# A change to a kernel

A Trainium2 kernel in raw Bass. Each change is traced through the code before it is run; then its result is given, and at the end why.

## The inputs

The reference program's inputs, by name, type and shape:

~~~text
x: float32 [16, 512, 128]
adj: float32 [16, 512, 512]
L0_gnn_eps: float32 [1]
L0_gnn_W1: float32 [128, 256]
L0_gnn_b1: float32 [256]
L0_gnn_W2: float32 [256, 128]
L0_gnn_b2: float32 [128]
L1_gnn_w_se: float32 [3, 128]
L1_gnn_b_se: float32 [3]
L1_gnn_conv1_w: float32 [128, 128, 1]
L1_gnn_bn1_g: float32 [128]
L1_gnn_bn1_b: float32 [128]
L1_gnn_bn1_m: float32 [128]
L1_gnn_bn1_v: float32 [128]
L1_gnn_conv2_w: float32 [128, 128, 17]
L1_gnn_bn2_g: float32 [128]
L1_gnn_bn2_b: float32 [128]
L1_gnn_bn2_m: float32 [128]
L1_gnn_bn2_v: float32 [128]
L1_gnn_w_msg: float32 [128, 128]
L1_gnn_b_msg: float32 [128]
L1_gnn_w_ih: float32 [384, 256]
L1_gnn_b_ih: float32 [384]
L1_gnn_w_hh: float32 [384, 128]
L1_gnn_b_hh: float32 [384]
L2_gnn_W: float32 [128, 128]
L2_gnn_a1: float32 [128]
L2_gnn_a2: float32 [128]
L2_gnn_g1: float32 [512]
L2_gnn_b1: float32 [512]
L2_gnn_g2: float32 [512]
L2_gnn_b2: float32 [512]
L2_gnn_g3: float32 [128]
L2_gnn_b3: float32 [128]
L3_gnn_W_w: float32 [128, 128]
L3_gnn_W_b: float32 [128]
L3_gnn_a_w: float32 [256]
L3_gnn_a_b: float32 [1]
~~~

## The kernel

This version passes the check below. Parts that the changes do not touch are left out, as marked.

~~~python
from contextlib import ExitStack
import numpy as np
import concourse.bass as bass
from concourse import mybir
P = 128
ALU = mybir.AluOpType
ACT = mybir.ActivationFunctionType
AX = mybir.AxisListType
F32 = mybir.dt.float32
F32R = mybir.dt.float32r
I32 = mybir.dt.int32
LN_EPS = 1e-5
SLOPE = 0.2
RSQRT_MAGIC = float(0x5F3759DF)
RSQRT_STEPS = 11
STAT_STEPS = 4 + 1 + 4 + 3
ROOT_STEPS = 12
COLS = ["b1_0", "b1_1", "bn1_v", "bn2_v", "bn1_g", "bn2_g", "bn1_m", "bn2_m", "bn1_b", "bn2_b",
        "b_ih_r", "b_ih_z", "b_ih_n", "b_hh_r", "b_hh_z", "b_hh_n", "g3", "b3", "a1", "a2", "l3_a1", "l3_a2", "W_b",
        "g1_0", "g1_1", "g1_2", "g1_3", "be1_0", "be1_1", "be1_2", "be1_3",
        "g2_0", "g2_1", "g2_2", "g2_3", "be2_0", "be2_1", "be2_2", "be2_3"]
CI = {n: i for i, n in enumerate(COLS)}
ROWS = ["b2", "b_msg", "W_b"]
RI = {n: i for i, n in enumerate(ROWS)}
class Steps:
    def __init__(self, eng, sem, b, per_batch):
        self.eng, self.sem, self.base, self.per, self.k = eng, sem, b * per_batch, per_batch, 0
    def did(self, ins):
        ins.then_inc(self.sem, 1)
        self.k += 1
    def wait(self):
        self.eng.wait_ge(self.sem, self.base + self.k)
    def end(self):
        assert self.k == self.per, (self.k, self.per)
class NormTiles:
    def __init__(self, bn, mv, v, y, h, a):
        self.bn, self.mv, self.v, self.y, self.h, self.a = bn, mv, v, y, h, a
# ... lines 38 to 43 left out
        st.did(eng.scalar_tensor_tensor(out=tmp, in0=y, scalar=-0.5, in1=y, op0=ALU.mult, op1=ALU.mult))
# ... lines 45 to 47 left out
        st.did(eng.scalar_tensor_tensor(out=y, in0=tmp, scalar=1.5, in1=y, op0=ALU.add, op1=ALU.mult))
    st.wait()
def norm_stats(eng, st, src, t):
    for c in range(4):
        st.did(eng.bn_stats(t.bn[:, c, :], src[:, c, :]))
    st.wait()
    st.did(eng.memset(t.v[:, 0:1], 0.0))
    for c in range(4):
        st.did(eng.bn_aggr(t.mv[:, c, :], t.bn[:, c, :]))
    st.wait()
    st.did(eng.tensor_scalar(t.v[:, :], t.mv[:, :, 1], LN_EPS, None, ALU.add))
    st.wait()
    st.did(eng.tensor_scalar(t.y[:, :].bitcast(I32), t.v[:, :].bitcast(I32), -0.5, RSQRT_MAGIC, ALU.mult, ALU.add))
    st.did(eng.tensor_scalar(t.h[:, :], t.v[:, :], -0.5, None, ALU.mult))
    st.end()
def norm_root(pool, st, t, c15):
    for i in range(3):
        if i:
            st.wait()
        st.did(pool.tensor_tensor(t.a[:, :], t.y[:, :], t.y[:, :], ALU.mult))
        st.wait()
        st.did(pool.tensor_tensor(t.a[:, :], t.a[:, :], t.h[:, :], ALU.mult))
        st.wait()
        st.did(pool.tensor_tensor(t.a[:, :], t.a[:, :], c15[:, :], ALU.add))
        st.wait()
        st.did(pool.tensor_tensor(t.y[:, :], t.y[:, :], t.a[:, :], ALU.mult))
    st.end()
def norm_apply(eng, sem, dst, src, t):
    for c in range(4):
        eng.tensor_scalar(dst[:, c, :], src[:, c, :], t.mv[:, c, 0:1], t.y[:, c:c + 1],
                          ALU.subtract, ALU.mult).then_inc(sem, 1)
def build(nc, x_tok, x_fm, adj_t, w1, w2, cols, rows, scal, masks, w_se, conv1, conv2, w_msg, w_ih, w_hh,
          l2_w, l2_wt, l3_w, l3_wt, ident_in, out):
    B, N, D = x_tok.shape
    C = N // P
    TAPS = conv2.shape[1]
    PAD = TAPS // 2
    BN = B * N
    with ExitStack() as ctx:
        def sb(name, shape, dt=F32):
            return ctx.enter_context(nc.sbuf_tensor(name, shape, dt))
        def sem(name):
            return ctx.enter_context(nc.semaphore(name))
        x2_dram = nc.dram_tensor("x2_dram", (B, P, C * D), F32).ap()
        wh_dram = nc.dram_tensor("wh_dram", (B, P, C * D), F32).ap()
        hp_dram = nc.dram_tensor("hp_dram", (B, P, N), F32).ap()
        ei_dram = nc.dram_tensor("ei_dram", (B, 1, N), F32).ap()
        bank = [ctx.enter_context(nc.psum_tensor(f"bank{i}", [P, 512], F32)) for i in range(8)]
        def tok(t):
            return t[:, :].rearrange("p (c d) -> p c d", c=C)
        def pair(name, shape):
            return tmp.enter_context(nc.sbuf_tensor(name + "_hi", shape, F32R)), \
                tmp.enter_context(nc.sbuf_tensor(name + "_lo", shape, F32R))
        with ExitStack() as tmp:
# ... lines 102 to 106 left out
            w2s = tmp.enter_context(nc.sbuf_tensor("w2s", [P, 2, D], F32))
            wmsg = tmp.enter_context(nc.sbuf_tensor("wmsg", [P, D], F32))
        WSLOTS = 4
        RING = B - WSLOTS
        def adj_slot(b):
            return (b + RING - WSLOTS) % RING + WSLOTS
        adj = sb("adj", [P, B, C, N])
# ... lines 114 to 120 left out
        PTs = [sb(f"PT{i}", [P, N]) for i in range(C)]
        ebc = [sb(f"ebc{i}", [P, N]) for i in range(2)]
        outk_ = sb("outk", [P, C, D])
        st2_ = sb("st2", [P, C, B, 6])
        ET = sb("ET", [B * C, P])
# ... lines 126 to 130 left out
        row = sb("row", [P, len(ROWS), D])
# ... lines 132 to 135 left out
        l3wt = sb("l3wt", [P, D])
        ident = sb("ident", [P, P])
        ones = sb("ones", [P, P])
# ... lines 139 to 146 left out
        v34 = sb("v34", [P, 2])
# ... lines 148 to 154 left out
        yk = sb("yk", [P, C, D])
        x1T = sb("x1T", [P, 2, N])
        zero = sb("zero", [P, 1])
        gate = sb("gate", [P, 1])
        msg = sb("msg", [P, C, D])
        AT = sb("AT", [P, C, N])
# ... lines 161 to 166 left out
        whk = sb("whk", [P, C, D])
        E12 = sb("E12", [P, B, C, 2])
        c15 = sb("c15", [P, C])
        def norm_tiles(name):
            return NormTiles(bn=sb(name + "_bn", [P, C, 6]), mv=sb(name + "_mv", [P, C, 2]),
                             v=sb(name + "_v", [P, C]), y=sb(name + "_y", [P, C]),
                             h=sb(name + "_h", [P, C]), a=sb(name + "_a", [P, C]))
        na = norm_tiles("na")
        nb = norm_tiles("nb")
# ... lines 176 to 204 left out
        LT = AT
        hpT = nT
        diag = tzT
        SE = slice(64, P)
# ... lines 209 to 213 left out
        s_pre = sem("s_pre")
# ... lines 215 to 224 left out
        s_st = {n: sem(f"s_stat{n}") for n in (1, 2, 3, 4)}
        s_rt = {n: sem(f"s_root{n}") for n in (1, 2, 3, 4)}
# ... lines 227 to 267 left out
        DIST = [6, 7, 1, 2]
        STAT3 = 1 + RSQRT_STEPS + 4
        STAT1 = 22 + RSQRT_STEPS
        PB = [4, 5, 6, 4]
        PA = [yk[:].rearrange("p c d -> p (c d)"), x2k[:].rearrange("p c d -> p (c d)"), x1T[:, 0, :], x1T[:, 1, :]]
        block = ctx.enter_context(nc.Block())
        N_WLOAD = 17
        PRE_STEPS = 7 + 3 + RSQRT_STEPS + 4
        GATES = 4
        S_STEPS = 7
        def iterations(eng, iteration):
            iteration(0, 0, True, False)
            with eng.Fori(0, (B - 2) // 2) as i:
                iteration(i * 2 + 1, 1, False, False)
                iteration(i * 2 + 2, 0, False, False)
            iteration(B - 1, 1, False, True)
        s_ET = sem("s_ET")
        s_ETc = sem("s_ETc")
        s_eist = sem("s_eist")
        s_mbp = sem("s_mbp")
# ... lines 288 to 312 left out
        s_x2l = sem("s_x2l")
# ... lines 314 to 316 left out
        s_y3 = sem("s_y3")
        s_ln3 = sem("s_ln3")
        s_x3t = sem("s_x3t")
        s_x3T = sem("s_x3T")
        s_h3 = sem("s_h3")
        s_hb = sem("s_hb")
        s_ef = sem("s_ef")
        s_efx = sem("s_efx")
        s_g = sem("s_g")
        s_num = sem("s_num")
        s_den = sem("s_den")
        s_numc = sem("s_numc")
        s_denc = sem("s_denc")
        s_nt = sem("s_nt")
        s_dt = sem("s_dt")
        s_wr = sem("s_wr")
        s_y4 = sem("s_y4")
        s_ln4 = sem("s_ln4")
        s_out = sem("s_out")
        s_on = sem("s_on")
        hT, x2l, elT, pT4, eT4, y3 = xT, xk, hidT[:, 0, :], hidT[:, 1, :], zT[:, 0, :], yk
        x3T = x1T[:, 0, :]
        hB = msg
        gB = whk
        numT = x1T[:, 1, :]
        fx = sb("fx", [P, 2, 2, C])
        fw = sb("fw", [P, 3, C])
        denr = PTs[0]
        y4 = AT[:, 1, :].rearrange("p (c d) -> p c d", c=C)
        outk = outk_[:, :, :]
        x3k = [x2k, AT[:, 2, :].rearrange("p (c d) -> p c d", c=C)]
        def raw(at, n):
            return adj[:, WSLOTS:WSLOTS + 2].rearrange("p s c n -> p (s c n)")[:, at:at + n]
        SPLITS = ((w1p, 0), (conv1p, 2 * D), (whhp, 3 * D), (wihp, 6 * D), (conv2p, 12 * D))
        def flat_of(t):
            return t[:, :] if len(t.shape) == 2 else t[:, :, :].rearrange("p a b -> p (a b)")
        def hi_size(t):
            return int(np.prod(t.shape[1:]))
        @block.sync
        def _(sp):
# ... lines 357 to 366 left out
            def load_adj(b):
                sp.dma_start(adj[:, adj_slot(b)], adj_t[b].rearrange("(c p) i -> p c i", p=P)).then_inc(s_adj, 16)
            def load_x(b):
                sp.dma_start(xk[:], x_tok[b].rearrange("(c p) d -> p c d", p=P)).then_inc(s_x, 16)
                sp.dma_start(xT[:], x_fm[b]).then_inc(s_x, 16)
# ... lines 372 to 376 left out
            def store_x2(b):
                sp.wait_ge(s_ln2, C * (b + 1))
                sp.dma_start(x2_dram[b], x2k[:].rearrange("p c d -> p (c d)")).then_inc(s_x2st, 16)
            def store_wh(b):
                sp.wait_ge(s_whk, b + 1)
                sp.dma_start(wh_dram[b], whk[:].rearrange("p c d -> p (c d)")).then_inc(s_whst, 16)
# ... lines 383 to 403 left out
            def load_ebc(b, p, s):
                sp.dma_start(ebc[p][:], ei_dram[b].broadcast_to((P, N))).then_inc(s, 16)
# ... lines 406 to 419 left out
            def load_ebc_again(b, p):
                sp.wait_ge(s_lC, C * (b - 1))
                sp.wait_ge(s_ebcC, 16 * b)
                load_ebc(b, p, s_ebcC)
            load_ebc_again(2, 0)
            def third(t, p, more):
                if more > 1:
                    load_ebc_again(t + 3, 1 - p)
                sp.wait_ge(s_hpe, t + 1)
                sp.dma_start(hp_dram[t], hpT[:]).then_inc(s_hpst, 16)
                if more > 0:
                    sp.dma_start(whk[:].rearrange("p c d -> p (c d)"), wh_dram[t + 1]).then_inc(s_whl, 16)
# ... lines 432 to 438 left out
            sp.wait_ge(s_hpst, 16 * B)
            def load_h(b):
                if not (isinstance(b, int) and b == 0):
                    sp.wait_ge(s_elu, 3 * b)
                sp.dma_start(hT[:], hp_dram[b]).then_inc(s_hl, 16)
            def load_x2(b):
                if not (isinstance(b, int) and b == 0):
                    sp.wait_ge(s_y3, b)
                sp.dma_start(x2l[:].rearrange("p c d -> p (c d)"), x2_dram[b]).then_inc(s_x2l, 16)
            def fourth(t, ahead):
                if ahead > 1:
                    load_x2(t + 2)
                if ahead > 2:
                    load_h(t + 3)
                sp.wait_ge(s_ln4, C * (t + 1))
                sp.dma_start(out[t].rearrange("(c p) d -> p c d", p=P), outk).then_inc(s_out, 16)
            for b in range(3):
                load_h(b)
                if b < 2:
                    load_x2(b)
            with sp.Fori(0, B - 3) as t:
                fourth(t, 3)
            for t in range(B - 3, B):
                fourth(t, B - 1 - t)
            sp.wait_ge(s_out, 16 * B)
        @block.gpsimd
        def _(pool):
            pool.wait_ge(s_w, 16 * N_WLOAD)
            pool.wait_ge(s_pre, PRE_STEPS)
            def make_xb(b):
                pool.wait_ge(s_x, 32 * (b + 1))
                pool.wait_ge(s_agg, b + 1)
                pool.tensor_tensor(xk[:], xk[:], row[:, RI["b2"]:RI["b2"] + 1, :].broadcast_to((P, C, D)),
                                   ALU.add).then_inc(s_xb, 1)
            def x1_low(b, p):
                pool.wait_ge(s_x1T, 2 * (b + 1))
                pool.tensor_tensor(x1p[p][1][:], x1T[:, p, :], x1p[p][0][:].bitcast(F32),
                                   ALU.subtract).then_inc(s_x1l, 1)
            def c1_low(b):
                pool.wait_ge(s_c1T, 2 * (b + 1))
                pool.tensor_tensor(c1p[1][:, PAD:PAD + N], c1T[:], c1p[0][:, PAD:PAD + N].bitcast(F32),
                                   ALU.subtract).then_inc(s_c1l, 1)
            def relu_msg(b):
                pool.wait_ge(s_msgb, b + 1)
                pool.tensor_tensor(gate[:], zero[:], zero[:], ALU.add)
                pool.tensor_scalar(msg[:], msg[:], 0.0, None, ALU.max).then_inc(s_msgr, 1)
            def root(n, b, tiles):
                pool.wait_ge(s_st[n], STAT_STEPS * (b + 1))
                norm_root(pool, Steps(pool, s_rt[n], b, ROOT_STEPS), tiles, c15)
            def iteration(t, p, first, last):
                c1_low(t)
                relu_msg(t)
                if not last:
                    make_xb(t + 1)
                if not first:
                    root(2, t - 1, nb)
                if not last:
                    root(1, t + 1, na)
                    x1_low(t + 1, 1 - p)
# ... lines 498 to 514 left out
            with pool.Fori(1, B) as t:
                scores(t)
            def elu_sum(b):
                pool.wait_ge(s_elu, 3 * (b + 1))
                if not (isinstance(b, int) and b == 0):
                    pool.wait_ge(s_et, b)
                pool.tensor_tensor(elT, eT4, pT4, ALU.add).then_inc(s_el, 1)
            def fourth(t, p, first, last):
                if not last:
                    root(3, t + 1, na)
                    if not (isinstance(t, int) and t == B - 2):
                        elu_sum(t + 2)
                root(4, t, nb)
            elu_sum(0)
            root(3, 0, na)
            elu_sum(1)
            fourth(0, 0, True, False)
            with pool.Fori(1, B - 2) as t:
                fourth(t, 0, False, False)
            fourth(B - 2, 0, False, False)
            fourth(B - 1, 1, False, True)
        @block.scalar
        def _(act):
            act.wait_ge(s_w, 16 * N_WLOAD)
            act.wait_ge(s_pre, PRE_STEPS)
            def hidden(b):
                for h in range(2):
                    act.wait_ge(s_hid, 2 * b + h + 1)
                    if not (isinstance(b, int) and b == 0):
                        act.wait_ge(s_y, b)
                    act.activation(hidT[:, h, :], bank[3 + h][:], ACT.Relu,
                                   bias=col[:, CI["b1_0"] + h:CI["b1_0"] + h + 1]).then_inc(s_hidr, 1)
            def x1_t(b, p, old):
                act.wait_ge(s_x1t, b + 1)
                if old:
                    act.wait_ge(s_gru, 6 * (b - 1))
                act.copy(x1p[p][0][:], bank[3][:]).then_inc(s_x1T, 1)
                act.copy(x1T[:, p, :], bank[3][:]).then_inc(s_x1T, 1)
            def x2_t(b):
                act.wait_ge(s_x2t, b + 1)
                if not (isinstance(b, int) and b == 0):
                    act.wait_ge(s_e, b)
                act.copy(x2T[:], bank[5][:]).then_inc(s_x2T, 1)
            def iteration(t, p, first, last):
                act.wait_ge(s_s, t + 1)
                if not first:
                    act.wait_ge(s_slr, S_STEPS * t)
                act.activation(Sx[SE, :], bank[1][SE, :], ACT.Identity, bias=mask[SE, 0:1]).then_inc(s_srow, 1)
                act.wait_ge(s_c1, t + 1)
                if not first:
                    act.wait_ge(s_cv, t)
                act.activation(c1p[0][:, PAD:PAD + N], bank[2][:], ACT.Relu, bias=bnbi[:, 0:1],
                               scale=bnsc[:, 0:1]).then_inc(s_c1T, 1)
                act.activation(c1T[:], bank[2][:], ACT.Relu, bias=bnbi[:, 0:1],
                               scale=bnsc[:, 0:1]).then_inc(s_c1T, 1)
                for c in range(C):
                    act.wait_ge(s_dist, C * t + c + 1)
                    if not first:
                        act.wait_ge(s_nmp, t)
                    act.activation(AT[:, c, :], bank[DIST[c]][:], ACT.Exp).then_inc(s_exp, 1)
                if not last:
                    hidden(t + 1)
                if not first:
                    x2_t(t - 1)
                act.wait_ge(s_cvx, t + 1)
                if not first:
                    act.wait_ge(s_gate, GATES * t)
                act.activation(xcp[0][:], xcT[:], ACT.Relu, bias=bnbi[:, 1:2]).then_inc(s_xc, 1)
                act.activation(xcT[:], xcT[:], ACT.Relu, bias=bnbi[:, 1:2]).then_inc(s_xc, 1)
                act.wait_ge(s_nmp, t + 1)
                act.copy(xnp_[0][:], bank[2][:]).then_inc(s_xn, 1)
                if not last:
                    x1_t(t + 1, 1 - p, not first)
                act.wait_ge(s_gate, GATES * t + 1)
                if not first:
                    act.wait_ge(s_tv, t)
                act.activation(ghT[:], bank[7][:], ACT.Identity,
                               bias=col[:, CI["b_hh_n"]:CI["b_hh_n"] + 1]).then_inc(s_gh, 1)
                act.wait_ge(s_gate, GATES * t + 2)
                act.wait_ge(s_xcl, t + 1)
                act.activation(trT[:], bank[4][:], ACT.Tanh, bias=half_b[:, 0:1], scale=0.5).then_inc(s_tr, 1)
                act.wait_ge(s_gate, GATES * t + 3)
                act.activation(tzT[:], bank[5][:], ACT.Tanh, bias=half_b[:, 1:2], scale=0.5).then_inc(s_tz, 1)
                act.wait_ge(s_gru, 6 * t + 2)
                act.activation(nT[:], nT[:], ACT.Tanh,
                               bias=col[:, CI["b_ih_n"]:CI["b_ih_n"] + 1]).then_inc(s_n, 1)
# ... lines 601 to 606 left out
            def normed(b, p, c, s):
                act.activation(LT[:, c, :], ebc[p][:], ACT.Identity, bias=tt1[:, b, c:c + 1],
                               scale=s1[:, c:c + 1]).then_inc(s, 1)
            act.wait_ge(s_ps, STAT1)
            def stats_tiles(b, p, first):
                act.wait_ge(s_ebc, 16 * (b + 1))
                for c in range(C):
                    if not first:
                        act.wait_ge(s_bB, C * (b - 1) + c + 1)
                    normed(b, p, c, s_lB)
# ... lines 617 to 621 left out
            def normed_all(b, p):
                act.wait_ge(s_ebcC, 16 * (b + 1))
                for c in range(C):
                    if not (isinstance(b, int) and b == 0):
                        act.wait_ge(s_z, C * (b - 1) + c + 1)
                    normed(b, p, c, s_lC)
            def product_out(t):
                act.wait_ge(s_hp, t + 1)
                if not (isinstance(t, int) and t == 0):
                    act.wait_ge(s_hpst, 16 * t)
                    act.wait_ge(s_hps, t)
                act.copy(hpT[:], bank[7][:]).then_inc(s_hpe, 1)
# ... lines 634 to 655 left out
            act.wait_ge(s_st3, STAT3)
            def elu(b):
                act.wait_ge(s_hl, 16 * (b + 1))
                if not (isinstance(b, int) and b == 0):
                    act.wait_ge(s_el, b)
                act.activation(pT4, hT[:], ACT.Relu, bias=a3[:, 1:2], scale=a3[:, 0:1]).then_inc(s_elu, 1)
                act.activation(eT4, hT[:], ACT.Relu, bias=a3[:, 3:4], scale=a3[:, 2:3]).then_inc(s_elu, 1)
                act.wait_ge(s_elu, 3 * b + 2)
                act.activation(eT4, eT4, ACT.Exp, scale=-1.0).then_inc(s_elu, 1)
            def head(b, first):
                act.wait_ge(s_x3t, b + 1)
                if not first:
                    act.wait_ge(s_h3, b)
                act.copy(x3T, bank[1][:]).then_inc(s_x3T, 1)
            def head_e(b, p, old):
                act.wait_ge(s_h3, b + 1)
                if old:
                    act.wait_ge(s_y4, C * (b - 1))
                ef = bank[7][:, 0:2 * C].rearrange("p (c k) -> p c k", c=C)
                for k in range(2):
                    act.activation(fx[:, p, k, :], ef[:, :, k], ACT.Exp, bias=ec[:, k:k + 1]).then_inc(s_efx, 1)
            def fourth(t, p, first, last):
                if not last and not (isinstance(t, int) and t == B - 2):
                    elu(t + 2)
                act.wait_ge(s_num, t + 1)
                if not first:
                    act.wait_ge(s_nt, t)
                act.copy(numT, bank[3][:]).then_inc(s_numc, 1)
                act.wait_ge(s_den, t + 1)
                if not first:
                    act.wait_ge(s_dt, t)
                act.copy(denr[0:1, :], bank[4][0:1, :]).then_inc(s_denc, 1)
                if not last:
                    head(t + 1, False)
                if not last:
                    head_e(t + 1, 1 - p, not first)
            elu(0)
            head(0, True)
            head_e(0, 0, False)
            elu(1)
            fourth(0, 0, True, False)
            with act.Fori(0, (B - 4) // 2) as i:
                fourth(i * 2 + 1, 1, False, False)
                fourth(i * 2 + 2, 0, False, False)
            fourth(B - 3, 1, False, False)
            fourth(B - 2, 0, False, False)
            fourth(B - 1, 1, False, True)
        @block.vector
        def _(dve):
            pre = Steps(dve, s_pre, 0, PRE_STEPS)
            pre.did(dve.memset(ones[:], 1.0))
            pre.did(dve.memset(zero[:], 0.0))
            pre.did(dve.memset(c15[:], 1.5))
            for h in c1p:
                pre.did(dve.memset(h[:, 0:PAD].bitcast(F32), 0.0))
                pre.did(dve.memset(h[:, PAD + N:].bitcast(F32), 0.0))
            dve.wait_ge(s_w, 16 * N_WLOAD)
            pre.wait()
            pre.did(dve.tensor_scalar(eps1[:], sc[:, 0:1], 1.0, None, ALU.add))
            pre.did(dve.tensor_scalar(AT[:, 0, 0:P], ones[:], col[:, CI["W_b"]:CI["W_b"] + 1], None, ALU.mult))
# ... lines 716 to 718 left out
            pre.did(dve.tensor_tensor(bnsc[:], bnr[:], col[:, CI["bn1_g"]:CI["bn1_g"] + 2], ALU.mult))
            pre.wait()
            pre.did(dve.tensor_tensor(bnt[:], bnsc[:], col[:, CI["bn1_m"]:CI["bn1_m"] + 2], ALU.mult))
            pre.wait()
# ... lines 723 to 760 left out
            def finish_x1(b):
                dve.wait_ge(s_rt[1], ROOT_STEPS * (b + 1))
                norm_apply(dve, s_ln1, yk, yk, na)
            def make_x2(b):
                dve.wait_ge(s_tv, b + 1)
                norm_stats(dve, Steps(dve, s_st[2], b, STAT_STEPS), tok(bank[5]), nb)
            def finish_x2(b):
                dve.wait_ge(s_rt[2], ROOT_STEPS * (b + 1))
                if not (isinstance(b, int) and b == 0):
                    dve.wait_ge(s_x2st, 16 * b)
                    dve.wait_ge(s_x2t, b)
                norm_apply(dve, s_ln2, x2k, tok(bank[5]), nb)
# ... lines 773 to 904 left out
            def leaky(b, c, made, done):
                dve.wait_ge(made, C * b + c + 1)
                dve.scalar_tensor_tensor(out=LT[:, c, :], in0=LT[:, c, :], scalar=SLOPE, in1=LT[:, c, :],
                                         op0=ALU.mult, op1=ALU.max).then_inc(done, 1)
# ... lines 909 to 927 left out
            def row_max(t, c, first):
                dve.wait_ge(s_zt, C * t + c + 1)
                if not first:
                    dve.wait_ge(s_ex, C * t)
                dve.tensor_reduce(nmax[:, c:c + 1], bank[c][:], AX.X, ALU.max, negate=True).then_inc(s_mx, 1)
            def row_diag(t, c):
                dve.wait_ge(s_ex, C * t + c + 1)
                dve.reciprocal(rrec[:, c:c + 1], rsum[:, c:c + 1]).then_inc(s_rr, 1)
                dve.wait_ge(s_rr, C * t + c + 1)
                dve.tensor_scalar(diag[:, c * P:(c + 1) * P], ident[:], rrec[:, c:c + 1], None,
                                  ALU.mult).then_inc(s_dg, 1)
            def masked(t, c):
                dve.wait_ge(s_pt, C * t + c + 1)
                dve.tensor_tensor(PA[c], bank[PB[c]][:], adj[:, t, c, :], ALU.mult).then_inc(s_pa, 1)
            def third_stats(t):
                dve.wait_ge(s_hpe, t + 1)
                dve.bn_stats(st3[:, t, :], hpT[:]).then_inc(s_hps, 1)
# ... lines 945 to 985 left out
            s3.did(dve.tensor_scalar(a3[:, 2:4], a3[:, 0:2], -1.0, None, ALU.mult))
            s3.end()
            def head(b):
                dve.wait_ge(s_et, b + 1)
                dve.wait_ge(s_x2l, 16 * (b + 1))
                dve.scalar_tensor_tensor(out=y3[:], in0=tok(bank[0]), scalar=-1.0, in1=x2l[:], op0=ALU.add,
                                         op1=ALU.add).then_inc(s_y3, 1)
                dve.wait_ge(s_y3, b + 1)
                norm_stats(dve, Steps(dve, s_st[3], b, STAT_STEPS), y3, na)
            def head_x3(b, p):
                dve.wait_ge(s_rt[3], ROOT_STEPS * (b + 1))
                norm_apply(dve, s_ln3, x3k[p], y3, na)
            def head_g(b, p, first):
                dve.wait_ge(s_h3, b + 1)
                dve.tensor_tensor(hB[:], tok(bank[2]), row[:, RI["W_b"]:RI["W_b"] + 1, :].broadcast_to((P, C, D)),
                                  ALU.add).then_inc(s_hb, 1)
                dve.wait_ge(s_hb, b + 1)
                dve.wait_ge(s_efx, 2 * (b + 1))
                if not first:
                    dve.wait_ge(s_num, b)
                for c in range(C):
                    dve.tensor_scalar(gB[:, c, :], hB[:, c, :], fx[:, p, 1, c:c + 1], None, ALU.mult).then_inc(s_g, 1)
            def tail(t, p):
                dve.wait_ge(s_dt, t + 1)
                dve.tensor_tensor(fw[:, 0, :], bank[6][:, 0:C], fx[:, p, 0, :], ALU.mult).then_inc(s_wr, 1)
                dve.wait_ge(s_wr, 3 * t + 1)
                dve.reciprocal(fw[:, 1, :], fw[:, 0, :]).then_inc(s_wr, 1)
                dve.wait_ge(s_wr, 3 * t + 2)
                dve.tensor_tensor(fw[:, 2, :], fw[:, 1, :], fx[:, p, 0, :], ALU.mult).then_inc(s_wr, 1)
                dve.wait_ge(s_wr, 3 * t + 3)
                dve.wait_ge(s_nt, t + 1)
                for c in range(C):
                    dve.scalar_tensor_tensor(out=y4[:, c, :], in0=tok(bank[5])[:, c, :], scalar=fw[:, 2, c:c + 1],
                                             in1=x3k[p][:, c, :], op0=ALU.mult, op1=ALU.add).then_inc(s_y4, 1)
                dve.wait_ge(s_y4, C * (t + 1))
                norm_stats(dve, Steps(dve, s_st[4], t, STAT_STEPS), y4, nb)
            def tail_out(t, first):
                dve.wait_ge(s_rt[4], ROOT_STEPS * (t + 1))
                if not first:
                    dve.wait_ge(s_out, 16 * t)
                norm_apply(dve, s_ln4, outk, y4, nb)
            def fourth(t, p, first, last):
                if not last:
                    head(t + 1)
                if not first:
                    tail_out(t - 1, isinstance(t, int) and t == 1)
                if not last:
                    head_x3(t + 1, 1 - p)
                tail(t, p)
                if not last:
                    head_g(t + 1, 1 - p, False)
            head(0)
            head_x3(0, 0)
            head_g(0, 0, True)
            fourth(0, 0, True, False)
            fourth(1, 1, False, False)
            with dve.Fori(0, (B - 4) // 2) as i:
                fourth(i * 2 + 2, 0, False, False)
                fourth(i * 2 + 3, 1, False, False)
            fourth(B - 2, 0, False, False)
            fourth(B - 1, 1, False, True)
            tail_out(B - 1, False)
        @block.tensor
        def _(pe):
            def mm(out_, w, x, start, stop):
                return pe.matmul(out_, w, x, start=start, stop=stop)
            def mm3(out_, w, x, start, stop):
                pe.matmul(out_, w[0], x[0], start=start, stop=False)
                pe.matmul(out_, w[0], x[1], start=False, stop=False)
                return pe.matmul(out_, w[1], x[0], start=False, stop=stop)
            def turn4(dst, src):
                for c in range(C):
                    ins = pe.transpose(dst[:, c * P:(c + 1) * P], src[:, c * P:(c + 1) * P], ident[:])
                return ins
            def flat(t):
                return t[:].rearrange("p c d -> p (c d)")
            pe.wait_ge(s_w, 16 * N_WLOAD)
            pe.wait_ge(s_pre, 7 + 2)
            a34 = col[:, CI["l3_a1"]:CI["l3_a1"] + 2]
            mm(bank[7][:, 0:2], l2w[:], col[:, CI["a1"]:CI["a1"] + 2], True, True)
            mm(bank[7][:, 2:4], l3w[:], a34, True, True)
            mm(bank[7][:, 4:6], AT[:, 0, 0:P], a34, True, True).then_inc(s_prep, 1)
            pe.wait_ge(s_pre, PRE_STEPS)
            pe.wait_ge(s_half, 4)
            def aggregate(b):
                pe.wait_ge(s_adj, 16 * (b + 1))
                pe.wait_ge(s_x, 32 * (b + 1))
                for c in range(C):
                    ins = mm(bank[4][:], xk[:, c, :], adj[:, adj_slot(b), c, :], c == 0, c == C - 1)
                ins.then_inc(s_agg, 1)
# ... lines 1076 to 1091 left out
            def turn_x1(b):
                pe.wait_ge(s_ln1, C * (b + 1))
                turn4(bank[3], flat(yk)).then_inc(s_x1t, 1)
            def turn_v(b):
                pe.wait_ge(s_gru, 6 * (b + 1))
                turn4(bank[5], vT).then_inc(s_tv, 1)
            def turn_x2(b):
                pe.wait_ge(s_ln2, C * (b + 1))
                turn4(bank[5], flat(x2k)).then_inc(s_x2t, 1)
# ... lines 1101 to 1133 left out
                def conv(k0, k1):
                    for k in range(k0, k1):
                        ins = mm3(bank[0][:], [w[:, k, :] for w in conv2p], [x[:, k:k + N] for x in c1p],
                                  k == 0, k == TAPS - 1)
                    return ins
# ... lines 1139 to 1171 left out
                def gate_part(g, w, x, start, stop):
                    gs = slice(g * D, (g + 1) * D)
                    return mm3(bank[4 + g][:], [v[:, gs] for v in w], x, start, stop)
# ... lines 1175 to 1232 left out
            third_product(B - 1, False)
            def head_turn(b, first):
                pe.wait_ge(s_el, b + 1)
                if not first:
                    pe.wait_ge(s_y3, b)
                turn4(bank[0], elT).then_inc(s_et, 1)
            def head_turn_x3(b, p):
                pe.wait_ge(s_ln3, C * (b + 1))
                turn4(bank[1], x3k[p][:, :, :].rearrange("p c d -> p (c d)")).then_inc(s_x3t, 1)
            def head_h(b, first):
                pe.wait_ge(s_x3T, b + 1)
                if not first:
                    pe.wait_ge(s_hb, b)
                    pe.wait_ge(s_efx, 2 * b)
                for c in range(C):
                    pe.matmul(bank[7][:, 2 * c:2 * c + 2], x3T[:, c * P:(c + 1) * P], v34[:], start=True, stop=True)
                    ins = mm(bank[2][:, c * D:(c + 1) * D], x3T[:, c * P:(c + 1) * P], l3wt[:], True, True)
                ins.then_inc(s_h3, 1)
            def tail_num(t, first):
                pe.wait_ge(s_g, C * (t + 1))
                if not first:
                    pe.wait_ge(s_denc, t)
                    pe.wait_ge(s_numc, t)
                for c in range(C):
                    ins = mm(bank[3][:], gB[:, c, :], adj[:, t, c, :], c == 0, c == C - 1)
                ins.then_inc(s_num, 1)
            def tail_den(t, p):
                for c in range(C):
                    ins = mm(bank[4][0:1, :], fx[:, p, 1, c:c + 1], adj[:, t, c, :], c == 0, c == C - 1)
                ins.then_inc(s_den, 1)
            def tail_turn(t, first):
                pe.wait_ge(s_numc, t + 1)
                if not first:
                    pe.wait_ge(s_y4, C * t)
                turn4(bank[5], numT).then_inc(s_nt, 1)
                pe.wait_ge(s_denc, t + 1)
                for c in range(C):
                    ins = mm(bank[6][:, c:c + 1], denr[0:1, c * P:(c + 1) * P], ones[0:1, 0:1], True, True)
                ins.then_inc(s_dt, 1)
            def fourth(t, p, first, last):
                if not last:
                    head_turn(t + 1, False)
                tail_num(t, first)
                tail_den(t, p)
                tail_turn(t, first)
                if not last:
                    head_turn_x3(t + 1, 1 - p)
                if not last:
                    head_h(t + 1, False)
            head_turn(0, True)
            head_turn_x3(0, 0)
            head_h(0, True)
            iterations(pe, fourth)
def s_columns(w_se):
    out = np.zeros((w_se.shape[1], 64), w_se.dtype)
    for block in (0, 32):
        for m in range(12):
            out[:, block + m] = w_se[m % 3]
    return out
def distance_rows(b_se, factors):
    out = np.zeros((64, 7), b_se.dtype)
    for block in (0, 32):
        for m in range(12):
            out[block + m, 0] = b_se[m % 3]
    out[:, 1:] = factors
    return out
def kernel(**inputs):
# ... lines 1300 to 1309 left out
    B, N, D = a["x"].shape
    def parts(v, n):
        return [v[i * P:(i + 1) * P] for i in range(n)]
# ... lines 1313 to 1339 left out
    args = [nc.dram_tensor(k, v.shape, mybir.dt.from_np(v.dtype), kind="ExternalInput").ap()
            for k, v in arrays.items()]
    out = nc.dram_tensor("out", (B, N, D), F32, kind="ExternalOutput").ap()
# ... lines 1343 to 1346 left out
~~~

## The check

Each version is built for the chip and then run in the instruction-level simulator with its race detector on. The run must end, and the outputs must be finite and agree with the reference within bounds. A version can fail by a data race, a semaphore race, a deadlock, NaN or inf, wrong values, a read of memory that it has not written, or a refusal by the build. The simulator fills memory that was never written with NaN and refuses most reads of bytes that still belong to an earlier tile.

## Change 1, to the kernel above

~~~diff
--- before.py
+++ after.py
@@ -71,6 +71,11 @@
         st.did(pool.tensor_tensor(t.a[:, :], t.a[:, :], c15[:, :], ALU.add))
         st.wait()
         st.did(pool.tensor_tensor(t.y[:, :], t.y[:, :], t.a[:, :], ALU.mult))
+def norm_shift(pool, st, t, zero):
+    st.wait()
+    st.did(pool.tensor_tensor(t.a[:, :], t.mv[:, :, 0], t.y[:, :], ALU.mult))
+    st.wait()
+    st.did(pool.tensor_tensor(t.h[:, :], zero[:, :], t.a[:, :], ALU.subtract))
     st.end()
 def norm_apply(eng, sem, dst, src, t):
     for c in range(4):
@@ -167,6 +172,7 @@
         whk = sb("whk", [P, C, D])
         E12 = sb("E12", [P, B, C, 2])
         c15 = sb("c15", [P, C])
+        zero4 = sb("zero4", [P, C])
         def norm_tiles(name):
             return NormTiles(bn=sb(name + "_bn", [P, C, 6]), mv=sb(name + "_mv", [P, C, 2]),
                              v=sb(name + "_v", [P, C]), y=sb(name + "_y", [P, C]),
@@ -272,7 +278,7 @@
         PA = [yk[:].rearrange("p c d -> p (c d)"), x2k[:].rearrange("p c d -> p (c d)"), x1T[:, 0, :], x1T[:, 1, :]]
         block = ctx.enter_context(nc.Block())
         N_WLOAD = 17
-        PRE_STEPS = 7 + 3 + RSQRT_STEPS + 4
+        PRE_STEPS = 8 + 3 + RSQRT_STEPS + 4
         GATES = 4
         S_STEPS = 7
         def iterations(eng, iteration):
@@ -281,6 +287,14 @@
                 iteration(i * 2 + 1, 1, False, False)
                 iteration(i * 2 + 2, 0, False, False)
             iteration(B - 1, 1, False, True)
+        def last_layer(eng, iteration):
+            iteration(0, 0, 0, 3)
+            iteration(1, 1, 1, 3)
+            with eng.Fori(0, (B - 6) // 2) as i:
+                iteration(i * 2 + 2, 0, 2, 3)
+                iteration(i * 2 + 3, 1, 2, 3)
+            for t in range(B - 4, B):
+                iteration(t, t % 2, 2, B - 1 - t)
         s_ET = sem("s_ET")
         s_ETc = sem("s_ETc")
         s_eist = sem("s_eist")
@@ -319,14 +333,12 @@
         s_x3t = sem("s_x3t")
         s_x3T = sem("s_x3T")
         s_h3 = sem("s_h3")
-        s_hb = sem("s_hb")
-        s_ef = sem("s_ef")
+        s_e3 = sem("s_e3")
         s_efx = sem("s_efx")
         s_g = sem("s_g")
         s_num = sem("s_num")
         s_den = sem("s_den")
         s_numc = sem("s_numc")
-        s_denc = sem("s_denc")
         s_nt = sem("s_nt")
         s_dt = sem("s_dt")
         s_wr = sem("s_wr")
@@ -336,12 +348,11 @@
         s_on = sem("s_on")
         hT, x2l, elT, pT4, eT4, y3 = xT, xk, hidT[:, 0, :], hidT[:, 1, :], zT[:, 0, :], yk
         x3T = x1T[:, 0, :]
-        hB = msg
+        den = msg[:].rearrange("p c d -> p (c d)")
         gB = whk
         numT = x1T[:, 1, :]
         fx = sb("fx", [P, 2, 2, C])
         fw = sb("fw", [P, 3, C])
-        denr = PTs[0]
         y4 = AT[:, 1, :].rearrange("p (c d) -> p c d", c=C)
         outk = outk_[:, :, :]
         x3k = [x2k, AT[:, 2, :].rearrange("p (c d) -> p c d", c=C)]
@@ -445,21 +456,22 @@
                 if not (isinstance(b, int) and b == 0):
                     sp.wait_ge(s_y3, b)
                 sp.dma_start(x2l[:].rearrange("p c d -> p (c d)"), x2_dram[b]).then_inc(s_x2l, 16)
-            def fourth(t, ahead):
-                if ahead > 1:
-                    load_x2(t + 2)
-                if ahead > 2:
-                    load_h(t + 3)
-                sp.wait_ge(s_ln4, C * (t + 1))
-                sp.dma_start(out[t].rearrange("(c p) d -> p c d", p=P), outk).then_inc(s_out, 16)
+            def fourth(t, p, age, left):
+                if left > 2:
+                    load_x2(t + 3)
+                    if not isinstance(t, int) or t + 4 < B:
+                        load_h(t + 4)
+                if age:
+                    store_out(t - 1)
+            def store_out(b):
+                sp.wait_ge(s_ln4, C * (b + 1))
+                sp.dma_start(out[b].rearrange("(c p) d -> p c d", p=P), outk).then_inc(s_out, 16)
             for b in range(3):
                 load_h(b)
-                if b < 2:
-                    load_x2(b)
-            with sp.Fori(0, B - 3) as t:
-                fourth(t, 3)
-            for t in range(B - 3, B):
-                fourth(t, B - 1 - t)
+                load_x2(b)
+            load_h(3)
+            last_layer(sp, fourth)
+            store_out(B - 1)
             sp.wait_ge(s_out, 16 * B)
         @block.gpsimd
         def _(pool):
@@ -484,7 +496,14 @@
                 pool.tensor_scalar(msg[:], msg[:], 0.0, None, ALU.max).then_inc(s_msgr, 1)
             def root(n, b, tiles):
                 pool.wait_ge(s_st[n], STAT_STEPS * (b + 1))
-                norm_root(pool, Steps(pool, s_rt[n], b, ROOT_STEPS), tiles, c15)
+                st = Steps(pool, s_rt[n], b, ROOT_STEPS)
+                norm_root(pool, st, tiles, c15)
+                st.end()
+            def root_shift(b):
+                pool.wait_ge(s_st[4], STAT_STEPS * (b + 1))
+                st = Steps(pool, s_rt[4], b, ROOT_STEPS + 2)
+                norm_root(pool, st, nb, c15)
+                norm_shift(pool, st, nb, zero4)
             def iteration(t, p, first, last):
                 c1_low(t)
                 relu_msg(t)
@@ -519,20 +538,20 @@
                 if not (isinstance(b, int) and b == 0):
                     pool.wait_ge(s_et, b)
                 pool.tensor_tensor(elT, eT4, pT4, ALU.add).then_inc(s_el, 1)
-            def fourth(t, p, first, last):
-                if not last:
-                    root(3, t + 1, na)
-                    if not (isinstance(t, int) and t == B - 2):
-                        elu_sum(t + 2)
-                root(4, t, nb)
+            def fourth(t, p, age, left):
+                if age:
+                    root_shift(t - 1)
+                if left > 1:
+                    root(3, t + 2, na)
+                if left > 2:
+                    elu_sum(t + 3)
             elu_sum(0)
             root(3, 0, na)
             elu_sum(1)
-            fourth(0, 0, True, False)
-            with pool.Fori(1, B - 2) as t:
-                fourth(t, 0, False, False)
-            fourth(B - 2, 0, False, False)
-            fourth(B - 1, 1, False, True)
+            root(3, 1, na)
+            elu_sum(2)
+            last_layer(pool, fourth)
+            root_shift(B - 1)
         @block.scalar
         def _(act):
             act.wait_ge(s_w, 16 * N_WLOAD)
@@ -662,50 +681,63 @@
                 act.activation(eT4, hT[:], ACT.Relu, bias=a3[:, 3:4], scale=a3[:, 2:3]).then_inc(s_elu, 1)
                 act.wait_ge(s_elu, 3 * b + 2)
                 act.activation(eT4, eT4, ACT.Exp, scale=-1.0).then_inc(s_elu, 1)
-            def head(b, first):
+            def copy_x3(b):
                 act.wait_ge(s_x3t, b + 1)
-                if not first:
+                if not (isinstance(b, int) and b == 0):
                     act.wait_ge(s_h3, b)
                 act.copy(x3T, bank[1][:]).then_inc(s_x3T, 1)
             def head_e(b, p, old):
-                act.wait_ge(s_h3, b + 1)
+                act.wait_ge(s_e3, b + 1)
                 if old:
                     act.wait_ge(s_y4, C * (b - 1))
                 ef = bank[7][:, 0:2 * C].rearrange("p (c k) -> p c k", c=C)
                 for k in range(2):
                     act.activation(fx[:, p, k, :], ef[:, :, k], ACT.Exp, bias=ec[:, k:k + 1]).then_inc(s_efx, 1)
-            def fourth(t, p, first, last):
-                if not last and not (isinstance(t, int) and t == B - 2):
-                    elu(t + 2)
+            def weigh(b, p):
+                act.wait_ge(s_h3, b + 1)
+                act.wait_ge(s_efx, 2 * (b + 1))
+                if not (isinstance(b, int) and b == 0):
+                    act.wait_ge(s_num, b)
+                for c in range(C):
+                    act.activation(gB[:, c, :], tok(bank[2])[:, c, :], ACT.Copy,
+                                   scale=fx[:, p, 1, c:c + 1]).then_inc(s_g, 1)
+            def norm4(b, age):
+                act.wait_ge(s_rt[4], (ROOT_STEPS + 2) * (b + 1))
+                if age:
+                    act.wait_ge(s_out, 16 * b)
+                for c in range(C):
+                    act.activation(outk[:, c, :], y4[:, c, :], ACT.Identity, bias=nb.h[:, c:c + 1],
+                                   scale=nb.y[:, c:c + 1]).then_inc(s_ln4, 1)
+            def fourth(t, p, age, left):
+                if left > 0:
+                    copy_x3(t + 1)
+                if left > 2:
+                    elu(t + 3)
+                if left > 0:
+                    head_e(t + 1, 1 - p, age)
                 act.wait_ge(s_num, t + 1)
-                if not first:
+                if age:
                     act.wait_ge(s_nt, t)
                 act.copy(numT, bank[3][:]).then_inc(s_numc, 1)
-                act.wait_ge(s_den, t + 1)
-                if not first:
-                    act.wait_ge(s_dt, t)
-                act.copy(denr[0:1, :], bank[4][0:1, :]).then_inc(s_denc, 1)
-                if not last:
-                    head(t + 1, False)
-                if not last:
-                    head_e(t + 1, 1 - p, not first)
+                if age:
+                    norm4(t - 1, age > 1)
+                if left > 0:
+                    weigh(t + 1, 1 - p)
             elu(0)
-            head(0, True)
+            elu(1)
+            elu(2)
+            copy_x3(0)
             head_e(0, 0, False)
-            elu(1)
-            fourth(0, 0, True, False)
-            with act.Fori(0, (B - 4) // 2) as i:
-                fourth(i * 2 + 1, 1, False, False)
-                fourth(i * 2 + 2, 0, False, False)
-            fourth(B - 3, 1, False, False)
-            fourth(B - 2, 0, False, False)
-            fourth(B - 1, 1, False, True)
+            weigh(0, 0)
+            last_layer(act, fourth)
+            norm4(B - 1, True)
         @block.vector
         def _(dve):
             pre = Steps(dve, s_pre, 0, PRE_STEPS)
             pre.did(dve.memset(ones[:], 1.0))
             pre.did(dve.memset(zero[:], 0.0))
             pre.did(dve.memset(c15[:], 1.5))
+            pre.did(dve.memset(zero4[:], 0.0))
             for h in c1p:
                 pre.did(dve.memset(h[:, 0:PAD].bitcast(F32), 0.0))
                 pre.did(dve.memset(h[:, PAD + N:].bitcast(F32), 0.0))
@@ -986,6 +1018,8 @@
             s3.did(dve.tensor_scalar(a3[:, 2:4], a3[:, 0:2], -1.0, None, ALU.mult))
             s3.end()
             def head(b):
+                if not (isinstance(b, int) and b == 0):
+                    dve.wait_ge(s_ln3, C * b)
                 dve.wait_ge(s_et, b + 1)
                 dve.wait_ge(s_x2l, 16 * (b + 1))
                 dve.scalar_tensor_tensor(out=y3[:], in0=tok(bank[0]), scalar=-1.0, in1=x2l[:], op0=ALU.add,
@@ -995,56 +1029,51 @@
             def head_x3(b, p):
                 dve.wait_ge(s_rt[3], ROOT_STEPS * (b + 1))
                 norm_apply(dve, s_ln3, x3k[p], y3, na)
-            def head_g(b, p, first):
-                dve.wait_ge(s_h3, b + 1)
-                dve.tensor_tensor(hB[:], tok(bank[2]), row[:, RI["W_b"]:RI["W_b"] + 1, :].broadcast_to((P, C, D)),
-                                  ALU.add).then_inc(s_hb, 1)
-                dve.wait_ge(s_hb, b + 1)
+            def denominator(b, p):
                 dve.wait_ge(s_efx, 2 * (b + 1))
-                if not first:
-                    dve.wait_ge(s_num, b)
-                for c in range(C):
-                    dve.tensor_scalar(gB[:, c, :], hB[:, c, :], fx[:, p, 1, c:c + 1], None, ALU.mult).then_inc(s_g, 1)
-            def tail(t, p):
+                if not (isinstance(b, int) and b == 0):
+                    dve.wait_ge(s_dt, b)
+                for c in range(C):
+                    f = fx[:, p, 1, c:c + 1]
+                    if c == 0:
+                        dve.tensor_scalar(den, adj[:, b, c, :], f, None, ALU.mult).then_inc(s_den, 1)
+                    else:
+                        dve.wait_ge(s_den, C * b + c)
+                        dve.scalar_tensor_tensor(out=den, in0=adj[:, b, c, :], scalar=f, in1=den, op0=ALU.mult,
+                                                 op1=ALU.add).then_inc(s_den, 1)
+            def weights(t, p):
                 dve.wait_ge(s_dt, t + 1)
                 dve.tensor_tensor(fw[:, 0, :], bank[6][:, 0:C], fx[:, p, 0, :], ALU.mult).then_inc(s_wr, 1)
                 dve.wait_ge(s_wr, 3 * t + 1)
                 dve.reciprocal(fw[:, 1, :], fw[:, 0, :]).then_inc(s_wr, 1)
                 dve.wait_ge(s_wr, 3 * t + 2)
                 dve.tensor_tensor(fw[:, 2, :], fw[:, 1, :], fx[:, p, 0, :], ALU.mult).then_inc(s_wr, 1)
+            def tail(t, p, age):
                 dve.wait_ge(s_wr, 3 * t + 3)
                 dve.wait_ge(s_nt, t + 1)
+                if age:
+                    dve.wait_ge(s_ln4, C * t)
                 for c in range(C):
                     dve.scalar_tensor_tensor(out=y4[:, c, :], in0=tok(bank[5])[:, c, :], scalar=fw[:, 2, c:c + 1],
                                              in1=x3k[p][:, c, :], op0=ALU.mult, op1=ALU.add).then_inc(s_y4, 1)
                 dve.wait_ge(s_y4, C * (t + 1))
                 norm_stats(dve, Steps(dve, s_st[4], t, STAT_STEPS), y4, nb)
-            def tail_out(t, first):
-                dve.wait_ge(s_rt[4], ROOT_STEPS * (t + 1))
-                if not first:
-                    dve.wait_ge(s_out, 16 * t)
-                norm_apply(dve, s_ln4, outk, y4, nb)
-            def fourth(t, p, first, last):
-                if not last:
-                    head(t + 1)
-                if not first:
-                    tail_out(t - 1, isinstance(t, int) and t == 1)
-                if not last:
-                    head_x3(t + 1, 1 - p)
-                tail(t, p)
-                if not last:
-                    head_g(t + 1, 1 - p, False)
+            def fourth(t, p, age, left):
+                if left > 1:
+                    head(t + 2)
+                weights(t, p)
+                if left > 0:
+                    denominator(t + 1, 1 - p)
+                tail(t, p, age)
+                if left > 1:
+                    dve.wait_ge(s_x3t, t + 1)
+                    head_x3(t + 2, p)
             head(0)
             head_x3(0, 0)
-            head_g(0, 0, True)
-            fourth(0, 0, True, False)
-            fourth(1, 1, False, False)
-            with dve.Fori(0, (B - 4) // 2) as i:
-                fourth(i * 2 + 2, 0, False, False)
-                fourth(i * 2 + 3, 1, False, False)
-            fourth(B - 2, 0, False, False)
-            fourth(B - 1, 1, False, True)
-            tail_out(B - 1, False)
+            head(1)
+            head_x3(1, 1)
+            denominator(0, 0)
+            last_layer(dve, fourth)
         @block.tensor
         def _(pe):
             def mm(out_, w, x, start, stop):
@@ -1060,7 +1089,7 @@
             def flat(t):
                 return t[:].rearrange("p c d -> p (c d)")
             pe.wait_ge(s_w, 16 * N_WLOAD)
-            pe.wait_ge(s_pre, 7 + 2)
+            pe.wait_ge(s_pre, 8 + 2)
             a34 = col[:, CI["l3_a1"]:CI["l3_a1"] + 2]
             mm(bank[7][:, 0:2], l2w[:], col[:, CI["a1"]:CI["a1"] + 2], True, True)
             mm(bank[7][:, 2:4], l3w[:], a34, True, True)
@@ -1239,50 +1268,54 @@
             def head_turn_x3(b, p):
                 pe.wait_ge(s_ln3, C * (b + 1))
                 turn4(bank[1], x3k[p][:, :, :].rearrange("p c d -> p (c d)")).then_inc(s_x3t, 1)
-            def head_h(b, first):
+            def head_ef(b):
                 pe.wait_ge(s_x3T, b + 1)
-                if not first:
-                    pe.wait_ge(s_hb, b)
+                if not (isinstance(b, int) and b == 0):
                     pe.wait_ge(s_efx, 2 * b)
                 for c in range(C):
-                    pe.matmul(bank[7][:, 2 * c:2 * c + 2], x3T[:, c * P:(c + 1) * P], v34[:], start=True, stop=True)
-                    ins = mm(bank[2][:, c * D:(c + 1) * D], x3T[:, c * P:(c + 1) * P], l3wt[:], True, True)
+                    ins = mm(bank[7][:, 2 * c:2 * c + 2], x3T[:, c * P:(c + 1) * P], v34[:], True, True)
+                ins.then_inc(s_e3, 1)
+            def head_h(b):
+                if not (isinstance(b, int) and b == 0):
+                    pe.wait_ge(s_g, C * b)
+                for c in range(C):
+                    mm(bank[2][:, c * D:(c + 1) * D], x3T[:, c * P:(c + 1) * P], l3wt[:], True, False)
+                    ins = mm(bank[2][:, c * D:(c + 1) * D], ones[0:1, :], row[0:1, RI["W_b"], :], False, True)
                 ins.then_inc(s_h3, 1)
-            def tail_num(t, first):
+            def tail_den(t, age):
+                pe.wait_ge(s_den, C * (t + 1))
+                if age:
+                    pe.wait_ge(s_y4, C * t)
+                for c in range(C):
+                    ins = mm(bank[6][:, c:c + 1], den[:, c * P:(c + 1) * P], ones[:, 0:1], True, True)
+                ins.then_inc(s_dt, 1)
+            def tail_num(t, c0, c1):
+                for c in range(c0, c1):
+                    ins = mm(bank[3][:], gB[:, c, :], adj[:, t, c, :], c == 0, c == C - 1)
+                return ins
+            def fourth(t, p, age, left):
+                if left > 1:
+                    head_turn(t + 2, False)
+                tail_den(t, age)
+                if left > 0:
+                    head_turn_x3(t + 1, 1 - p)
                 pe.wait_ge(s_g, C * (t + 1))
-                if not first:
-                    pe.wait_ge(s_denc, t)
+                if age:
                     pe.wait_ge(s_numc, t)
-                for c in range(C):
-                    ins = mm(bank[3][:], gB[:, c, :], adj[:, t, c, :], c == 0, c == C - 1)
-                ins.then_inc(s_num, 1)
-            def tail_den(t, p):
-                for c in range(C):
-                    ins = mm(bank[4][0:1, :], fx[:, p, 1, c:c + 1], adj[:, t, c, :], c == 0, c == C - 1)
-                ins.then_inc(s_den, 1)
-            def tail_turn(t, first):
+                tail_num(t, 0, 2)
+                if left > 0:
+                    head_ef(t + 1)
+                tail_num(t, 2, C).then_inc(s_num, 1)
+                if left > 0:
+                    head_h(t + 1)
                 pe.wait_ge(s_numc, t + 1)
-                if not first:
-                    pe.wait_ge(s_y4, C * t)
                 turn4(bank[5], numT).then_inc(s_nt, 1)
-                pe.wait_ge(s_denc, t + 1)
-                for c in range(C):
-                    ins = mm(bank[6][:, c:c + 1], denr[0:1, c * P:(c + 1) * P], ones[0:1, 0:1], True, True)
-                ins.then_inc(s_dt, 1)
-            def fourth(t, p, first, last):
-                if not last:
-                    head_turn(t + 1, False)
-                tail_num(t, first)
-                tail_den(t, p)
-                tail_turn(t, first)
-                if not last:
-                    head_turn_x3(t + 1, 1 - p)
-                if not last:
-                    head_h(t + 1, False)
             head_turn(0, True)
+            head_turn(1, False)
             head_turn_x3(0, 0)
-            head_h(0, True)
-            iterations(pe, fourth)
+            head_ef(0)
+            head_h(0)
+            last_layer(pe, fourth)
 def s_columns(w_se):
     out = np.zeros((w_se.shape[1], 64), w_se.dtype)
     for block in (0, 32):
~~~

### Trace

1. Hunks in order.
 - `norm_root` loses `st.end()`. New `norm_shift` makes two Pool ops writing `t.a`, `t.h`.
 - `zero4` [P,4] added; `PRE_STEPS` becomes 8+3+...
 - `last_layer(eng, iteration)` is a new loop driver.
 - Semaphores: `s_hb`, `s_ef`, `s_denc` go, `s_e3` comes. `msg` is now `den`; `denr` goes.
 - SP: loads run one batch further ahead; `store_out(t-1)`.
 - Pool: `root_shift`, new order, `elu_sum(t+3)`.
 - ACT: `copy_x3`, `head_e` on `s_e3`, `weigh` writes `gB`, `norm4` writes `outk`.
 - DVE: `zero4` memset, `head(t+2)`, `denominator` into `den`, `weights`, `tail`; `head_g` and `tail_out` go.
 - PE: `s_pre` wait 8+2; `head_ef` (bank 7), `head_h` (bank 2 with a bias row), `tail_den` (bank 6), `tail_num` in halves (bank 3).

2. Step counts. `norm_root` makes 3×4 = 12 steps. `root` calls `st.end()` with 12; `root_shift` uses 12+2 and ends inside `norm_shift`. `s_rt[4]` bases are 14·b and `norm4` waits `(ROOT_STEPS + 2) * (b + 1)`. Memsets before the main pre steps: ones, zero, c15, zero4 and 4 pads = 8. PE's 8+2 then covers `eps1` and the `AT` write. `zero4` is written before Pool's `PRE_STEPS` wait. All agree.

3. Loop coverage. `last_layer` runs 0, 1, pairs from 2 through B-5, then B-4..B-1 with left 3,2,1,0 (for even B, as the old driver also needed). `load_x2(t+3)`, `elu(t+3)` and `elu_sum(t+3)` end at t=B-4 with batch B-1. `load_h(t+4)` is guarded at B-4. `head(t+2)` and `root(3,t+2)` end at t=B-3. Every batch is served once, with parity p = t%2.

4. Does the prologue block?
 - Pool: `elu_sum(0)`, `root(3,0)`, `elu_sum(1)`, `root(3,1)`, `elu_sum(2)`.
 - ACT: `elu(2)` needs s_el≥2, from `elu_sum(1)`, which needs DVE `head(0)`, which needs s_et≥1 from PE `head_turn(0)`. It also needs s_hl≥48: `load_h(2)` sits behind `load_x2(1)` waiting s_y3≥1, given by `head(0)`.
 - PE `head_turn(1)` needs s_el≥2 and s_y3≥1; DVE `head(1)` then runs, and `load_x2(2)` needs s_y3≥2.
 - `denominator(0)` needs s_efx≥2: `head_turn_x3(0)` (s_ln3≥4), `copy_x3(0)`, `head_ef(0)`, `head_e(0)`. None waits on DVE after `head_x3(0)`.
No cycle.

5. t=0. PE: `head_turn(2)` (s_el≥3, s_y3≥2), `tail_den(0)` (s_den≥4), `head_turn_x3(1)` (s_ln3≥8), s_g≥4, half of num, `head_ef(1)` (s_x3T≥2, s_efx≥2), rest, `head_h(1)` (s_g≥4). ACT: `copy_x3(1)` (s_x3t≥2), `elu(3)` (s_el≥3, s_hl≥64), `head_e(1)` (s_e3≥2), num copy, `weigh(1)`. DVE: `head(2)` (s_et≥3, s_x2l≥48), `weights(0)` (s_dt≥1), `denominator(1)` (s_efx≥4), `tail(0)` (s_nt≥1), `head_x3(2)` (s_rt[3]≥36, from Pool `root(3,2)`). Each is supplied by an earlier or parallel line.

6. t=1 and a middle trip. Does `store_out` behind the loads stall `norm4`? At t, `norm4(t-1)` needs s_out≥16(t-1), so `store_out(t-2)` in SP trip t-1. Ahead of it are `load_x2(t+2)` (s_y3≥t+2, DVE `head(t+1)` in trip t-1) and `load_h(t+3)` (s_elu≥3(t+3), `elu(t+2)` in ACT trip t-1). Both are older than trip t. `elu(t+3)` needs `load_h(t+3)`, issued there, and `elu_sum(t+2)` from Pool trip t-1. `tail(t)` waits s_ln4≥4t; ACT does `numT` first, so PE reaches s_nt. `root_shift(t-1)` needs stats from DVE trip t-1. At t=1 `norm4(0, False)` needs no store. The last trips are closed by `root_shift(B-1)`, `norm4(B-1)` and `store_out(B-1)`. No cycle appears.

7. SBUF reuse.
 - `den`: c=0 waits s_dt≥b, so PE finished the previous batch; each add waits `C * b + c`.
 - `gB`: now written by ACT, after s_num≥b. Its first write follows s_h3, a PE increment after the third phase's products; the Trainium skill says matmuls complete in program order.
 - `x3T`: `copy_x3` waits s_h3≥b, after both readers.
 - `y3` and `na`: `head` waits s_ln3≥C·b.
 - `x3k[p]`: `head_x3(t+2)` waits s_x3t≥t+1, and `tail(t)`'s reads end at s_y4≥C(t+1).
 - `y4` and `nb`: s_ln4≥C·t precedes the rewrite and the new stats; s_rt[4] covers Pool's reads.
 - `fx[p]`: s_y4≥C(b-1) follows `weights`, which follows s_dt, which follows s_den. `weigh`'s own reads lie behind s_num.
 - `outk`: s_out≥16b.

8. PSUM. Bank 0: s_y3. Bank 1: the previous `head_ef` waited s_x3T. Bank 2: `head_h` waits s_g≥C·b. Bank 3: s_numc. Banks 5 and 6: `tail_den` waits s_y4≥C·t, after DVE's bank 6 read (through s_wr) and bank 5 reads; the later `turn4` to bank 5 follows it on PE. Bank 7: s_efx≥2b. The removed `s_hb` is replaced by s_g, and `s_denc` guarded bank 4 and `denr`, both unused now.
 Could the split bank 3 group be broken by `head_ef`? Its starts clear bits in bank 7 only. In bank 2, each start for column block c clears the whole bank's bits, but the earlier block's two matmuls are already complete, and its bias add follows its own start directly.

9. Values. den[p,i] = Σc adj·f, and the matmul with `ones[:, 0:1]` sums over partitions, giving column c of bank 6 for i = cP+p: the old denominator. `ones[0:1, :]` with `row[0:1, RI["W_b"], :]` adds W_b[d] to every row, as `head_g` did. `norm4` gives y4·rstd + (0 − mean·rstd). `t.h` is last read as −v/2 in `norm_root`, before `norm_shift` overwrites it behind a wait. Right on all three.

10. Operands. `ACT.Copy` with a [P,1] scale: the Trainium skill says ACTIVATE takes scale as a per-partition pointer; no bias is passed. `norm_shift` is all SBUF on Pool. Matmul operands are fp32 SBUF, outputs within one bank. `zero4` costs 16 bytes a partition. Is a dynamic index `adj[:, b, c, :]` on DVE new? `masked` already reads `adj[:, t, c, :]` there.

11. Semaphores. s_den, s_g, s_ln4, s_e3 each have one incrementing engine. s_hl and s_x2l loads are each issued only after the previous was consumed; `store_out` b needs s_ln4, which followed the previous store. The bodies of `third`, `third_product` and `scores` are partly left out; no printed line of theirs uses the removed names.

12. Weighing. No fault was found. The riskiest new access is ACT writing `gB` while PE may still read the previous batch, closed by `act.wait_ge(s_num, b)`; next is `den`, closed by `dve.wait_ge(s_dt, b)`. The residual risk is the Copy operand form and unseen lines. The forecast is a pass.

Verdict before the run: it passes the check (chance of passing: 85 in 100).

### Result

The version passed the check.

## Why change 1 passed

A near version failed with a data race:

~~~text
RaceCondition: Single-core race (core 0)
WRITE(yk) without proper synchronization with prior op READ(yk) which is DVE instruction #1529, but this WRITE is only synchronized with DVE instructions through #1528.
Prior Instruction I-3390 : DVE TensorScalarPtr wait:S[s_root3]>=12 out=[dt.float32@x2k_set:[[512, 128], [1, 128]]] in=[dt.float32@yk_set:[[512, 128], [1, 128]], dt.float32@na_mv_set:[[8, 128], [1, 1]], dt.float32@na_y_set:[[4, 128], [1, 1]]] op0=AluOpType.subtract reverse0=False op1=AluOpType.mult reverse1=False apply_transpose=False is_tensor_scalar_addr=False is_scalar_tensor_tensor=False is_tensor_tensor_scan=False negate_second_output=False  update:S[s_ln3]++1
[cut]
~~~

From that version to this one:

~~~diff
--- before.py
+++ after.py
@@ -1019,4 +1019,6 @@
             s3.end()
             def head(b):
+                if not (isinstance(b, int) and b == 0):
+                    dve.wait_ge(s_ln3, C * b)
                 dve.wait_ge(s_et, b + 1)
                 dve.wait_ge(s_x2l, 16 * (b + 1))
~~~

The easiest place to break was `y3` (that is, `yk`) on the Vector engine. `head(b)` rewrites all of `y3`, while the four instructions of `norm_apply(dve, s_ln3, x3k[p], y3, na)` for batch b-1 read it on the same queue.

Before the change, `head_g` stood between them. Its `dve.wait_ge(s_h3, b + 1)` came after `s_x3T` and `s_x3t`, which came after the Tensor engine's `pe.wait_ge(s_ln3, C * (b + 1))`, so those reads were known complete.

The change removes `head_g` and issues `head(1)` right after `head_x3(0, 0)`. The wait on `s_et` does not replace it: `head_turn(1, False)` is issued before `head_turn_x3(0, 0)`. In a later trip, `head_turn(t + 2)` follows a wait for s_ln3 of C·(t+1), one batch short.

`dve.wait_ge(s_ln3, C * b)` closes this. The near version lacks exactly that line. Its message names as prior reader I-3390, with `s_root3>=12` = 12·(0+1) and output `x2k`, which is `head_x3(0, 0)`. The writer is cut; likely it is the first write of `head(1)`.

The rule, from the message, is that such a rewrite on the Vector engine, by an instruction that does not itself read the buffer, needs a wait or an explicit drain covering the earlier read. Harm on a chip from this pair is not run.

The trace in hindsight. The forecast was right. Step 7 decided it, with "`y3` and `na`: `head` waits s_ln3≥C·b", which is the line the near version lacks. It did not say why the wait is needed: the removed `s_h3` wait of `head_g`, and the `s_et` wait falling one batch short. Step 5 lists the waits of `head(2)` without s_ln3≥8, and step 12 ranked other accesses as riskiest. 

Step 7's first-write argument for `gB` and step 11's remark on removed names rest partly on left-out lines. The pass settles, for the build and simulator, step 12's doubts about the Copy operand form and unseen lines.

To carry over. When a change removes a block or moves a rewrite earlier on one Vector queue, list which of the removed waits proved, through other engines, that the queue's own earlier reads of that buffer were complete, and find the new wait that proves it.
